# A change to a kernel

A Trainium2 kernel in raw Bass. Each change is traced through the code before it is run; then its result is given, and at the end why.

## The inputs

The reference program's inputs, by name, type and shape:

~~~text
x: float32 [16, 128, 256]
ctx_1024: float32 [16, 128, 256]
g_xattn: float32 [1]
g_ffn: float32 [1]
L0_xattn_ln_g: float32 [256]
L0_xattn_ln_b: float32 [256]
L0_xattn_cln_g: float32 [256]
L0_xattn_cln_b: float32 [256]
L0_xattn_Wq: float32 [256, 1024]
L0_xattn_Wkv: float32 [256, 128]
L0_xattn_Wo: float32 [1024, 256]
L0_xattn_Wff1: float32 [256, 2048]
L0_xattn_Wff2: float32 [1024, 256]
L0_ffn_gate_w: float32 [8, 256]
L0_ffn_up_w: float32 [8, 256, 256]
L0_ffn_up_b: float32 [8, 256]
L0_ffn_down_w: float32 [8, 256, 256]
L0_ffn_down_b: float32 [8, 256]
L0_ffn_sh_up_w: float32 [256, 256]
L0_ffn_sh_up_b: float32 [256]
L0_ffn_sh_down_w: float32 [256, 256]
L0_ffn_sh_down_b: float32 [256]
~~~

## The kernel

This version passes the check below. Parts that the changes do not touch are left out, as marked.

~~~python
from contextlib import ExitStack
import numpy as np
import concourse.bass as bass
from concourse import mybir
F32 = mybir.dt.float32
F32R = mybir.dt.float32r
I32 = mybir.dt.int32
ALU = mybir.AluOpType
ACT = mybir.ActivationFunctionType
AX = mybir.AxisListType
P = 128
NB, D = 16, 256
H, DH = 16, 64
FF = 1024
NE, HID = 8, 256
KT = D // P
NG = NB // 2
GT = 2 * P
NU = 8
NFF = FF // P
EPS = 1e-5
NEWTON = 3
LN_STEPS = 9 + 3 * NEWTON
RSQRT_GUESS = 0x5F3759DF
WO_T = H * DH // P
NEXT = ["K", "V", "QP0", "QP1"]
MIX_PRO = ["TXc", "TXx"] + NEXT
MIX_MID = ["QP2", "FF0", "FF1", "QP3", "FF2", "FF3", "FF4", "X1T", "FF5", "TXc", "FF6", "GL", "FF7",
           "TXx"] + NEXT
MIX_FIRST = [n for n in MIX_MID if n not in ("X1T", "GL")]
MIX_LAST = [n for n in MIX_MID if n not in ["TXc", "TXx"] + NEXT]
def mix_index(name, g, first, last):
    if g is None:
        return MIX_PRO.index(name)
    if first:
        return len(MIX_PRO) + MIX_FIRST.index(name)
    base = len(MIX_PRO) + len(MIX_FIRST) - len(MIX_MID)
    return g * len(MIX_MID) + (base + (MIX_LAST if last else MIX_MID).index(name))
def ln_base(call):
    return call * LN_STEPS
def mix_bank(name, g, first, last):
    if g is None or first:
        return mix_index(name, g, first, last) % 3
    return (len(MIX_PRO) + len(MIX_FIRST) + (MIX_LAST if last else MIX_MID).index(name)) % 3
CHUNKS_A = ["wkv", "wq0", "wq1", "ff1_0", "ff2_0", "wo_0", "ff1_1", "ff1_2", "ff2_1", "wo_1", "ff1_3"]
EARLY = 4
CHUNK_SLOT = {0: [4, 5], 1: [6], 3: [7], 4: [8, 9], 5: [10]}
NCA = len(CHUNKS_A)
NPOS = NE + 1
STEPS = 4
ST = 4 * P
NSTEP = NPOS * STEPS
TPS = ST // P
USE_X1T, USE_GL, USE_LT = 2, 5, 8
USE_CT = 2 * (NSTEP - 1) + 3
USE_BIAS = USE_CT + 4
USE_END = USE_BIAS + NB // 2
def down_use(step):
    if isinstance(step, int):
        return {0: 0, 1: 3, 2: 6, NSTEP - 1: USE_END}.get(step, 2 * step + 3)
    return step * 2 + 3
def program(nc, x, ctx_in, g_xattn, g_ffn, ln_g, ln_b, cln_g, cln_b, Wq, Wkv, Wo, Wff1, Wff2,
            gate_w, up_w, up_b, down_w, down_b, sh_up_w, sh_up_b, sh_down_w, sh_down_b, out):
    stack = ExitStack()
    with stack:
        def sb(name, shape, dt=F32):
            return stack.enter_context(nc.sbuf_tensor(name, shape, dt))
        def sem(name):
            return stack.enter_context(nc.semaphore(name))
# ... lines 70 to 78 left out
        stage = sb("stage", [P, 2, 1024])
        ident = sb("ident", [P, P])
        NROW = 4 + NE + 1 + NE
# ... lines 82 to 106 left out
        bn = sb("bn", [P, 6, 6])
        mean = sb("mean", [P, 6])
        var = sb("var", [P, 6])
        rt = sb("rt", [P, 6])
        ry = sb("ry", [P, 6])
        xmT = [sb("xmT_h", [P, KT, NB * P], F32R), sb("xmT_l", [P, KT, NB * P], F32R)]
        lgT = sb("lgT", [NE, NB * P])
        rio = sb("rio", [P, NB, NE])
        bias = sb("bias", [P, KT, 1])
        g1 = sb("g1", [P, NB])
        g2 = sb("g2", [P, NB])
        g3 = sb("g3", [P, NB])
        lg, ga = [t.rearrange("p (t e) -> p t e", t=NB) for t in (th[:, 0:P], th[:, P:2 * P])]
        gb, oh1 = [t.rearrange("p (t e) -> p t e", t=NB) for t in (u1[:, 0:P], u1[:, P:2 * P])]
        comb = uf[:, 0:NPOS * NB].rearrange("p (c t) -> p c t", c=NPOS)
        ring = wq_t.rearrange("p a n -> p (a n)").rearrange("p (s m k n) -> p s m k n", s=2, m=4, k=KT)
        hh = q_t.rearrange("p a m n -> p (a m n)").rearrange("p (s a m n) -> p s a m n", s=2, a=2, m=KT)
# ... lines 124 to 127 left out
        bank = [stack.enter_context(nc.psum_tensor(f"bank{i}", [P, 512], F32)) for i in range(8)]
        sc_ps, t_ps, pv_ps, out_ps, mix_ps = bank[0:2], bank[2], bank[3], bank[4], bank[5:8]
        up_ps, dn_ps = bank[0:4], bank[4:8]
        rows_in = sem("rows_in")
        gates_loaded = sem("gates_loaded")
        dbrow_in = sem("dbrow_in")
        x_in = [sem(f"x_in{g}") for g in range(NG)]
        ctx_loaded = sem("ctx_loaded")
        stage_full = [sem("stage_full0"), sem("stage_full1")]
        stage_hi = sem("stage_hi")
        w_ready = sem("w_ready")
        ident_done = sem("ident_done")
        rio_done = sem("rio_done")
        zeros_done = sem("zeros_done")
        cols_filled = sem("cols_filled")
        cols_done = sem("cols_done")
        gw_done = sem("gw_done")
# ... lines 145 to 184 left out
        hh_done = sem("hh_done")
        h_ready = sem("h_ready")
        dn_filled = sem("dn_filled")
        dn_freed = sem("dn_freed")
        written = sem("written")
        block = stack.enter_context(nc.Block())
        def chunk_split(n):
            c, src = CHUNKS_A[n], stage[:, n % 2, :]
            i = int(c[-1])
            if c.startswith("wq"):
                return src, wq[0][:, i, :], wq[1][:, i, :]
            if c.startswith("ff1"):
                w = [t.rearrange("p k (h n) -> p (k h) n", h=2)[:, :, 256 * i:256 * i + 256] for t in wf1]
                return src.rearrange("p (k n) -> p k n", k=4), w[0], w[1]
            w = [t[:, 4 * i:4 * i + 4, :] for t in (wf2 if c.startswith("ff2") else wo)]
            return src.rearrange("p (k n) -> p k n", k=4), w[0], w[1]
        def chunk_loads(n):
            s = stage[:, n % 2, :]
            if n >= NCA:
                c = n - NCA
                s = s.rearrange("p (m k n) -> p m k n", m=2, k=KT)
                pair = (sh_up_w, sh_down_w) if c == 0 else (up_w[c - 1], down_w[c - 1])
                return [(s[:, m], w.rearrange("(k p) n -> p k n", p=P)) for m, w in enumerate(pair)]
            name = CHUNKS_A[n]
            if name == "wkv":
                return [(s[:, 0:KT * P].rearrange("p (k n) -> p k n", k=KT), Wkv.rearrange("(k p) n -> p k n", p=P))]
            i = int(name[-1])
            if name.startswith("wq"):
                return [(s, Wq[i * P:(i + 1) * P, :])]
            if name.startswith("ff1"):
                src = Wff1.rearrange("(k p) (h n) -> p k h n", p=P, h=2)[:, :, :, 256 * i:256 * i + 256]
                dst = s.rearrange("p (k h n) -> p k h n", k=KT, h=2)
                return [(dst[:, k], src[:, k]) for k in range(KT)]
            w = Wff2 if name.startswith("ff2") else Wo
            return [(s.rearrange("p (k n) -> p k n", k=4), w.rearrange("(k p) n -> p k n", p=P)[:, 4 * i:4 * i + 4, :])]
        def stage_value(n):
            return 16 * sum(len(chunk_loads(m)) for m in range(n % 2, n + 1, 2))
        def halves(bank_ap, two):
            return bank_ap[:, :].rearrange("p (a n) -> p a n", a=two)
        @block.sync
        def _(sp):
            def load_x(g):
                sp.dma_start(xs[:, 2 * g:2 * g + 2, :], x[2 * g:2 * g + 2].rearrange("b p d -> p b d")
                             ).then_inc(x_in[g], 16)
            def load_ctx(g):
                if g > 0:
                    sp.wait_ge(cnorm_done, g)
                sp.dma_start(ct[:, :, :], ctx_in[2 * g:2 * g + 2].rearrange("b p d -> p b d")
                             ).then_inc(ctx_loaded, 16)
            def load_chunk(n):
                if n >= 2:
                    sp.wait_ge(w_ready, n - 1)
                for dst, src in chunk_loads(n):
                    sp.dma_start(dst, src).then_inc(stage_full[n % 2], 16)
            load_ctx(0)
            load_x(0)
            for n in range(NCA):
                load_chunk(n)
                if n == EARLY - 1:
                    for g in range(1, NG):
                        load_x(g)
                    load_ctx(1)
            for g in range(2, NG):
                load_ctx(g)
            for c in range(NPOS):
                load_chunk(NCA + c)
            for s in range(STEPS):
                sp.wait_ge(dn_freed, USE_BIAS + 2 * s + 2 if s < STEPS - 1 else USE_END + 2)
                sp.dma_start(out[TPS * s:TPS * (s + 1)].rearrange("b p d -> p b d"), xs[:, TPS * s:TPS * (s + 1), :]
                             ).then_inc(written, 16)
            sp.wait_ge(written, 16 * STEPS)
        @block.gpsimd
        def _(pool):
            pool.memset(ident[:, :], 0.0).then_inc(ident_done, 1)
            pool.wait_ge(ident_done, 1)
            pool.affine_select(out=ident[:, :], in_=ident[:, :], compare_op=ALU.not_equal, fill=1.0, base=0,
                               pattern=[[-1, P]], channel_multiplier=1).then_inc(ident_done, 1)
            def row(dst, v):
                return pool.dma_start(dst, v.rearrange("(a n) -> a n", a=1))
            for i, v in enumerate((ln_g, ln_b, cln_g, cln_b, sh_up_b)):
                row(rows[i:i + 1, :], v).then_inc(rows_in, 16)
            pool.dma_start(rows[5:5 + NE, :], up_b).then_inc(rows_in, 16)
            pool.dma_start(rows[5 + NE:NROW, :], gate_w).then_inc(rows_in, 16)
            for i, v in enumerate((g_xattn, g_ffn)):
                pool.dma_start(gates_in[:, i:i + 1], v.rearrange("(a n) -> a n", a=1).broadcast_to((P, 1))
                               ).then_inc(gates_loaded, 16)
            row(dbrow[0:1, :], sh_down_b).then_inc(dbrow_in, 16)
            pool.dma_start(dbrow[1:NPOS, :], down_b).then_inc(dbrow_in, 16)
            for e in range(NE):
                last = pool.memset(rio[:, :, e:e + 1], float(NE - e))
            last.then_inc(rio_done, 1)
            def split_lo(n):
                src, hi, lo = chunk_split(n)
                pool.wait_ge(stage_hi, n + 1)
                pool.tensor_tensor(lo, src, hi.bitcast(F32), ALU.subtract).then_inc(w_ready, 1)
            def iteration(g, first=False, last=False):
                for s in range(NU):
                    u = g * NU + s
                    pool.wait_ge(rden_done, u + 1)
                    pool.tensor_tensor(pr[:, s % 2], pr[:, s % 2],
                                       rden[:, s % 2, :].unsqueeze(2).broadcast_to((P, 4, P)),
                                       ALU.mult).then_inc(probs_ready, 1)
                    pool.wait_ge(uh_done, u + 1)
                    pool.tensor_tensor(uT[1][:, s % 2, :], uf[:, :], uT[0][:, s % 2, :].bitcast(F32),
                                       ALU.subtract).then_inc(u_ready, 1)
                    if first:
                        for n in CHUNK_SLOT.get(s, []):
                            split_lo(n)
            iteration(0, first=True)
            with pool.Fori(1, NG - 1) as g:
                iteration(g)
            iteration(NG - 1, last=True)
            for c in range(NPOS):
                n = NCA + c
                half = ring[:, c % 2]
                src = stage[:, n % 2, :].rearrange("p (m k n) -> p m k n", m=2, k=KT)
                if c == 0:
                    pool.wait_ge(mix_filled, mix_index("QP3", NG - 1, False, True) + 1)
                if c >= 2:
                    pool.wait_ge(dn_filled, down_use(STEPS * (c - 1) - 1) + 2)
                pool.wait_ge(stage_full[n % 2], stage_value(n))
                for m in range(2):
                    pool.tensor_scalar(half[:, 2 * m], src[:, m], 1.0, None, ALU.mult).then_inc(stage_hi, 1)
                pool.wait_ge(stage_hi, NCA + 2 * c + 2)
                for m in range(2):
                    done = pool.tensor_tensor(half[:, 2 * m + 1], src[:, m], half[:, 2 * m].bitcast(F32), ALU.subtract)
                done.then_inc(w_ready, 1)
        @block.scalar
        def _(act):
            act.wait_ge(gates_loaded, 32)
            act.activation(gates[:, :], gates_in[:, :], ACT.Tanh).then_inc(gates_done, 1)
            def transposed_hi(name, g, first, last, dst):
                act.wait_ge(mix_freed, mix_index(name, g, first, last) + 1)
                act.activation(dst[:, :, :], tf[:, :, :], ACT.Copy).then_inc(tfh_done, 1)
            def keys_values_hi(g, first, last):
                b = mix_ps[mix_bank("K", g, first, last)]
                act.wait_ge(mix_filled, mix_index("K", g, first, last) + 1)
                for a in range(2):
                    r = slice(DH * a, DH * a + DH)
                    done = act.activation(kz[0][r, :, a, :], b[r, 0:GT].rearrange("p (b n) -> p b n", b=2),
                                          ACT.Copy, scale=DH ** -0.5)
                done.then_inc(kh_done, 1)
                b = mix_ps[mix_bank("V", g, first, last)]
                act.wait_ge(mix_filled, mix_index("V", g, first, last) + 1)
                act.activation(vv[0][:, :, :], halves(b, 2)[:, :, 0:P], ACT.Copy).then_inc(vh_done, 1)
            def queries_hi(pair, g, first, last):
                b = mix_ps[mix_bank(f"QP{pair}", g, first, last)]
                act.wait_ge(mix_filled, mix_index(f"QP{pair}", g, first, last) + 1)
                act.activation(q[0][:, 2 * pair:2 * pair + 2, :], halves(b, 2), ACT.Copy).then_inc(qh_done, 1)
            def attended_hi(u, very_first):
                act.wait_ge(pv_filled, u + 1)
                if not very_first:
                    act.wait_ge(wo_done, u)
                v = pv_ps[:, :].rearrange("p (m a n) -> p m a n", m=2, a=2)
                for a in range(2):
                    r = slice(DH * a, DH * a + DH)
                    done = act.activation(oT[0][r, :, :], v[r, :, a, :], ACT.Copy)
                done.then_inc(oh_done, 1)
            def probs_hi(u, very_first):
                act.wait_ge(pT_filled, u + 1)
                if not very_first:
                    act.wait_ge(pv_filled, u)
                act.activation(pT[0][:, :], t_ps[:, :], ACT.Copy).then_inc(pTh_done, 1)
            def iteration(g, first=False, last=False):
                for s in range(NU + 2):
                    u = g * NU + s
                    if s >= 2:
                        attended_hi(u - 2, first and s == 2)
                    if 1 <= s <= NU:
                        act.wait_ge(mix_freed, mix_index(f"FF{s - 1}", g, first, last) + 1)
                        if not (first and s < 3):
                            act.wait_ge(ff2_done, u - 2)
                        act.activation(uT[0][:, (s - 1) % 2, :], uf[:, :], ACT.Copy).then_inc(uh_done, 1)
                    if s < NU:
                        act.wait_ge(nmax_done, u + 1)
                        if not (first and s < 2):
                            act.wait_ge(pT_filled, u - 1)
                        for h in range(4):
                            done = act.activation(pr[:, s % 2, h, :], sc_ps[s % 2][:, h * P:(h + 1) * P], ACT.Exp,
                                                  bias=nmax[:, s % 2, h:h + 1], accum_out=den[:, s % 2, h:h + 1])
                        done.then_inc(exp_done, 1)
                    if s == 0:
                        queries_hi(2, g, first, last)
                    if s == 2:
                        queries_hi(3, g, first, last)
                    if s == 6 and not last:
                        transposed_hi("TXc", g, first, last, cnT[0])
                    if 1 <= s <= NU:
                        probs_hi(u - 1, first and s == 1)
                    if s < NU:
                        b = mix_ps[mix_bank(f"FF{s}", g, first, last)]
                        act.wait_ge(mix_filled, mix_index(f"FF{s}", g, first, last) + 1)
                        if not (first and s == 0):
                            act.wait_ge(u1_done, u)
                        act.activation(th[:, :], b[:, GT:2 * GT], ACT.Tanh, scale=0.5).then_inc(tanh_done, 1)
                    if s == NU and not last:
                        transposed_hi("TXx", g, first, last, xnT[0])
                        keys_values_hi(g, first, last)
                if not last:
                    queries_hi(0, g, first, last)
                    queries_hi(1, g, first, last)
            transposed_hi("TXc", None, False, False, cnT[0])
            transposed_hi("TXx", None, False, False, xnT[0])
            keys_values_hi(None, False, False)
            queries_hi(0, None, False, False)
            queries_hi(1, None, False, False)
            iteration(0, first=True)
            with act.Fori(1, NG - 1) as g:
                iteration(g)
            iteration(NG - 1, last=True)
            def up_bias(pos):
                act.activation(bias[:, :, :], cols[:, :, bass.ds(pos + 4, 1)], ACT.Copy).then_inc(bias_done, 1)
            def hidden_hi(step, parity, pos, early=None):
                act.wait_ge(bias_done, pos + 1)
                for m in range(KT):
                    act.wait_ge(up_filled, KT * step + m + 1)
                    if early != 0:
                        act.wait_ge(h_ready, KT * step + (m - KT + 1))
                    act.activation(hf[:, m, :], up_ps[2 * parity + m][:, :], ACT.Silu,
                                   bias=bias[:, m, :]).then_inc(silu_done, 1)
                    act.wait_ge(silu_done, KT * step + m + 1)
                    if m == 0 and early not in (0, 1):
                        act.wait_ge(dn_filled, (down_use(step - 2) if early else step * 2 - 1) + 2)
                    act.activation(hh[:, parity, 0, m, :], hf[:, m, :], ACT.Copy).then_inc(hh_done, 1)
            act.wait_ge(cols_done, 1)
            up_bias(0)
# ... lines 411 to 421 left out
            for k in range(4):
                act.wait_ge(dn_filled, USE_CT + k + 1)
                act.activation(cT[0][0:NPOS, k * 512:(k + 1) * 512], dn_ps[(USE_CT + k) % 4][0:NPOS, :],
                               ACT.Copy).then_inc(cth_done, 1)
        @block.vector
        def _(dve):
            def norm_step(call, k, lo, hi, g_ctx, g_x, g_x1, after):
                c = slice(lo, hi)
                if k == 0:
# ... lines 431 to 467 left out
                done.then_inc(ln_step, 1)
            def norm_apply(call, tiles, dst, col, done):
                dve.wait_ge(ln_step, ln_base(call) + LN_STEPS)
                for i, t in enumerate(tiles):
                    last = dve.tensor_scalar(dst[:, i, :], t, mean[:, col + i:col + i + 1], ry[:, col + i:col + i + 1],
                                             ALU.subtract, ALU.mult)
                last.then_inc(done, 1)
            def x_tiles(g):
                return [xs[:, bass.ds(g * 2 + i, 1), :].rearrange("p a n -> p (a n)") for i in range(2)]
            def transposed(name, g, first, last, gn):
                isx = name == "TXx"
                dst, col = (xnT, 0) if isx else (cnT, 2)
                b = mix_ps[mix_bank(name, g, first, last)]
                n = mix_index(name, g, first, last)
                dve.wait_ge(mix_filled, n + 1)
                if isx:
                    dve.wait_ge(cnT_ready, gn + 1)
                elif g is not None:
                    dve.wait_ge(xnT_ready, gn)
                for k in range(KT):
                    done = dve.tensor_scalar(tf[:, k, :], b[:, k * GT:(k + 1) * GT], cols[:, k, col:col + 1],
                                             cols[:, k, col + 1:col + 2], ALU.mult, ALU.add)
                done.then_inc(mix_freed, 1)
                dve.wait_ge(tfh_done, gn * 2 + (2 if isx else 1))
                dve.tensor_tensor(dst[1][:, :, :], tf[:, :, :], dst[0][:, :, :].bitcast(F32), ALU.subtract
                                  ).then_inc(xnT_ready if isx else cnT_ready, 1)
            def keys_values_lo(g, first, last, gn):
                b = mix_ps[mix_bank("K", g, first, last)]
                dve.wait_ge(kh_done, gn + 1)
                for a in range(2):
                    r = slice(DH * a, DH * a + DH)
                    done = dve.scalar_tensor_tensor(
                        kz[1][r, :, a, :], b[r, 0:GT].rearrange("p (b n) -> p b n", b=2), DH ** -0.5,
                        kz[0][r, :, a, :].bitcast(F32), ALU.mult, ALU.subtract)
                done.then_inc(mix_freed, 1)
                b = mix_ps[mix_bank("V", g, first, last)]
                dve.wait_ge(vh_done, gn + 1)
                dve.tensor_tensor(vv[1][:, :, :], halves(b, 2)[:, :, 0:P], vv[0][:, :, :].bitcast(F32), ALU.subtract
                                  ).then_inc(mix_freed, 1)
            def queries_lo(pair, g, first, last, gn):
                b = mix_ps[mix_bank(f"QP{pair}", g, first, last)]
                dve.wait_ge(qh_done, gn * 4 + (pair + 1))
                dve.tensor_tensor(q[1][:, 2 * pair:2 * pair + 2, :], halves(b, 2),
                                  q[0][:, 2 * pair:2 * pair + 2, :].bitcast(F32), ALU.subtract).then_inc(mix_freed, 1)
            def split_hi(n):
                src, hi, _ = chunk_split(n)
                dve.wait_ge(stage_full[n % 2], stage_value(n))
                dve.tensor_copy(hi, src).then_inc(stage_hi, 1)
            def early_split(n):
                split_hi(n)
                src, hi, lo = chunk_split(n)
                dve.wait_ge(stage_hi, n + 1)
                dve.tensor_tensor(lo, src, hi.bitcast(F32), ALU.subtract).then_inc(w_ready, 1)
            for t in kz + gw:
                last = dve.memset(t[:].bitcast(F32), 0.0)
            last.then_inc(zeros_done, 1)
            dve.wait_ge(zeros_done, 1)
            dve.wait_ge(ctx_loaded, 16)
            dve.wait_ge(x_in[0], 16)
            for k in range(LN_STEPS):
                norm_step(0, k, 0, 4, 0, 0, None, None)
            norm_apply(0, [ct[:, i, :] for i in range(2)], xn[:, 2:4, :], 0, cnorm_done)
            norm_apply(0, x_tiles(0), xn[:, 0:2, :], 2, xnorm_done)
            dve.wait_ge(cols_filled, 1)
            dve.tensor_copy(cols[:, :, :], bank[0][:, 0:KT * NROW].rearrange("p (k n) -> p k n", k=KT)
                            ).then_inc(cols_done, 1)
            dve.wait_ge(cols_done, 1)
            dve.wait_ge(stage_full[0], stage_value(0))
            kv = stage[:, 0, 0:KT * P].rearrange("p (k a n) -> p k a n", k=KT, a=2)
            both = [(w, a, slice(DH * h, DH * h + DH)) for w, a in ((wkk, 0), (wv, 1)) for h in range(2)]
            for w, a, r in both:
                last = dve.tensor_copy(w[0][:, :, r], kv[:, :, a, :])
            last.then_inc(stage_hi, 1)
            dve.wait_ge(stage_hi, 1)
            for w, a, r in both:
                last = dve.tensor_tensor(w[1][:, :, r], kv[:, :, a, :], w[0][:, :, r].bitcast(F32), ALU.subtract)
            last.then_inc(w_ready, 1)
            transposed("TXc", None, False, False, 0)
            transposed("TXx", None, False, False, 0)
            early_split(1)
            keys_values_lo(None, False, False, 0)
            early_split(2)
            queries_lo(0, None, False, False, 0)
            queries_lo(1, None, False, False, 0)
            early_split(3)
            gate_cols = cols[:, :, 5 + NE:NROW]
            dve.tensor_copy(gw[0][:, :, 0:NE], gate_cols).then_inc(gw_done, 1)
            dve.wait_ge(gw_done, 1)
            dve.tensor_tensor(gw[1][:, :, 0:NE], gate_cols, gw[0][:, :, 0:NE].bitcast(F32), ALU.subtract
                              ).then_inc(gw_done, 1)
            def attended_lo(u):
                dve.wait_ge(oh_done, u + 1)
                v = pv_ps[:, :].rearrange("p (m a n) -> p m a n", m=2, a=2)
                for a in range(2):
                    r = slice(DH * a, DH * a + DH)
                    done = dve.tensor_tensor(oT[1][r, :, :], v[r, :, a, :], oT[0][r, :, :].bitcast(F32), ALU.subtract)
                done.then_inc(o_ready, 1)
            def x1_split(g, b):
                at = bass.ds(g * GT, GT)
                dve.tensor_scalar(xmT[0][:, :, at], halves(b, KT), 1.0, None, ALU.mult).then_inc(xmh_done, 1)
                dve.wait_ge(xmh_done, g + 1)
                return dve.tensor_tensor(xmT[1][:, :, at], halves(b, KT), xmT[0][:, :, at].bitcast(F32), ALU.subtract)
            def iteration(g, first=False, last=False):
                call = g + 1
                lo, hi = 4 if last else 0, 4 if first else 6
                at_step = 0
                def small_step():
                    nonlocal at_step
                    if at_step < LN_STEPS:
                        norm_step(call, at_step, lo, hi, None if last else g + 1, None if last else g + 1,
                                  None if first else g - 1, (xnorm_done, g + 1))
                    at_step += 1
                for s in range(NU + 2):
# ... lines 581 to 591 left out
                    if s == 0 and not first:
                        dve.wait_ge(x1_done, g)
                    small_step()
                    if s >= 2:
                        attended_lo(u - 2)
                    small_step()
                    if first:
                        for n in CHUNK_SLOT.get(s, []):
                            split_hi(n)
                    if s == 0:
                        queries_lo(2, g, first, last, g)
                    if s == 2:
                        queries_lo(3, g, first, last, g)
                    if s == 5 and not first:
                        dve.wait_ge(mix_filled, mix_index("X1T", g, first, last) + 1)
# ... lines 607 to 609 left out
                    if s == 7 and not first:
                        b = mix_ps[mix_bank("GL", g, first, last)]
                        dve.wait_ge(mix_filled, mix_index("GL", g, first, last) + 1)
                        dve.tensor_copy(lgT[:, bass.ds(g * GT - GT, GT)], b[0:NE, 0:GT]).then_inc(mix_freed, 1)
                    if s < NU:
                        dve.wait_ge(exp_done, u + 1)
# ... lines 616 to 619 left out
                    if 1 <= s <= NU:
                        dve.wait_ge(pTh_done, u)
                        dve.tensor_tensor(pT[1][:, :], t_ps[:, :], pT[0][:, :].bitcast(F32), ALU.subtract
                                          ).then_inc(pT_ready, 1)
                    small_step()
# ... lines 625 to 662 left out
            def hidden_lo(step, parity):
                for m in range(KT):
                    dve.wait_ge(hh_done, KT * step + m + 1)
                    dve.tensor_tensor(hh[:, parity, 1, m, :], hf[:, m, :], hh[:, parity, 0, m, :].bitcast(F32),
                                      ALU.subtract).then_inc(h_ready, 1)
            def add_expert(use, j, pos, first_bank):
                for half in range(2):
                    b = dn_ps[(first_bank + half) % 4]
                    dve.wait_ge(dn_filled, use + (half + 1))
                    if not (isinstance(use, int) and use == 0):
                        dve.wait_ge(dn_freed, use + half)
                    for i in range(2):
                        t = TPS * j + 2 * half + i
# ... lines 676 to 681 left out
            def link(ins):
                nonlocal k
                k += 1
                ins.then_inc(gate_step, 1)
                dve.wait_ge(gate_step, k)
# ... lines 687 to 695 left out
            dve.wait_ge(dn_filled, USE_GL + 1)
            dve.tensor_copy(lgT[:, (NG - 1) * GT:NG * GT], dn_ps[USE_GL % 4][0:NE, 0:GT]).then_inc(dn_freed, 1)
            hidden_lo(3, 1)
            add_expert(down_use(2), 2, 0, down_use(2))
            def per_tile(v):
                return v[:, :].unsqueeze(2).broadcast_to((P, NB, NE))
# ... lines 702 to 745 left out
            for n in range(4):
                dve.wait_ge(cth_done, n + 1)
                dve.tensor_tensor(cT[1][0:NPOS, n * 512:(n + 1) * 512], dn_ps[(USE_CT + n) % 4][0:NPOS, :],
                                  cT[0][0:NPOS, n * 512:(n + 1) * 512].bitcast(F32), ALU.subtract).then_inc(dn_freed, 1)
            for n in range(NB // 2):
                use = USE_BIAS + n
# ... lines 752 to 757 left out
        def _(pe):
            def matmul3(ps, wts, mov, first, last):
                pe.matmul(ps, wts[1], mov[0], start=first, stop=False, skip_group_check=True)
                pe.matmul(ps, wts[0], mov[0], start=False, stop=False, skip_group_check=True)
                return pe.matmul(ps, wts[0], mov[1], start=False, stop=last, skip_group_check=True)
            def mix(name, g, first, last):
                n = mix_index(name, g, first, last)
                if not (isinstance(n, int) and n < 3):
                    pe.wait_ge(mix_freed, n - 2)
                return mix_ps[mix_bank(name, g, first, last)]
            def transposes(b, tiles):
                for i in range(2):
                    for k in range(KT):
                        done = pe.transpose(b[:, k * GT + i * P:k * GT + (i + 1) * P], tiles[:, i, k * P:(k + 1) * P],
                                            ident[:, :])
                return done
            def norm_T(name, g, first, last, gn):
                b = mix(name, g, first, last)
                isx = name == "TXx"
                pe.wait_ge(xnorm_done if isx else cnorm_done, gn + 1)
                transposes(b, xn[:, 0:2] if isx else xn[:, 2:4]).then_inc(mix_filled, 1)
            def keys(g, first, last, gn):
                b = mix("K", g, first, last)
                pe.wait_ge(cnT_ready, gn + 1)
                for k in range(KT):
                    done = matmul3(b[:, 0:GT], [w[:, k, :] for w in wkk], [t[:, k, :] for t in cnT], k == 0, k == KT - 1)
                done.then_inc(mix_filled, 1)
            def values(g, first, last, gn):
                b = mix("V", g, first, last)
                for i in range(2):
                    for k in range(KT):
                        done = matmul3(b[:, i * GT:(i + 1) * GT], [t[:, k, i * P:(i + 1) * P] for t in cnT],
                                       [w[:, k, :].unsqueeze(1).broadcast_to((P, 2, P)) for w in wv],
                                       k == 0, k == KT - 1)
                done.then_inc(mix_filled, 1)
            def queries(pair, g, first, last, gn):
                b = mix(f"QP{pair}", g, first, last)
                pe.wait_ge(xnT_ready, gn + 1)
                for i in range(2):
                    m = 2 * pair + i
                    for k in range(KT):
                        done = matmul3(b[:, i * GT:(i + 1) * GT], [w[:, k, m * P:(m + 1) * P] for w in wq],
                                       [t[:, k, :] for t in xnT], k == 0, k == KT - 1)
                done.then_inc(mix_filled, 1)
            def logits(b, g):
                for k in range(KT):
                    done = matmul3(b[:, 0:GT], [w[:, k, :] for w in gw],
                                   [t[:, k, bass.ds(g * GT, GT)] for t in xmT], k == 0, k == KT - 1)
                return done
            def attend(u, s, very_first):
                pe.wait_ge(pT_ready, u + 1)
                if not very_first:
                    pe.wait_ge(o_ready, u)
                matmul3(pv_ps[:, :], [t[:, s % 2, :] for t in vv], [t[:, :] for t in pT], True, True
                        ).then_inc(pv_filled, 1)
            def project(u, s, last_of_group):
                pe.wait_ge(o_ready, u + 1)
                b = s % 2
                for m in range(2):
                    done = matmul3(out_ps[:, b * D:(b + 1) * D], [t[:, m, :] for t in oT],
                                   [w[:, 2 * (s // 2) + m, :] for w in wo], False, last_of_group)
                done.then_inc(wo_done, 1)
            def iteration(g, first=False, last=False):
                def chunk(n):
                    if first:
                        pe.wait_ge(w_ready, n + 1)
                for s in range(NU + 2):
                    u = g * NU + s
                    if s < NU:
                        if not (first and s < 2):
                            pe.wait_ge(exp_done, u - 1)
                        if s in (0, 2):
                            name = f"QP{s // 2}"
                            n = mix_index(name, None, False, False) if first else mix_index(name, g - 1, False, False)
                            pe.wait_ge(mix_freed, n + 1)
                        if s in (4, 6):
# ... lines 834 to 899 left out
                done = pe.transpose(bank[0][:, k * NROW:(k + 1) * NROW], rows[:, k * P:(k + 1) * P],
                                    ident[0:NROW, 0:NROW])
            done.then_inc(cols_filled, 1)
            pe.wait_ge(zeros_done, 1)
            norm_T("TXc", None, False, False, 0)
            norm_T("TXx", None, False, False, 0)
            pe.wait_ge(w_ready, 1)
            keys(None, False, False, 0)
            values(None, False, False, 0)
            pe.wait_ge(w_ready, 3)
            queries(0, None, False, False, 0)
            queries(1, None, False, False, 0)
            iteration(0, first=True)
            with pe.Fori(1, NG - 1) as g:
                iteration(g)
            iteration(NG - 1, last=True)
            def down_bank(use, bank_of):
                if not (isinstance(use, int) and use < 4):
                    pe.wait_ge(dn_freed, use - 3)
                return dn_ps[bank_of % 4]
            def up(step, parity, j, half, early):
                for m in range(KT):
                    if early is None or early >= 2:
                        pe.wait_ge(silu_done, KT * step + (m - 2 * KT + 1))
                    for k in range(KT):
                        done = matmul3(up_ps[2 * parity + m][:, :],
                                       [ring[:, half, a, k, m * P:(m + 1) * P] for a in range(2)],
                                       [t[:, k, j * ST:(j + 1) * ST] for t in xmT], k == 0, k == KT - 1)
                    done.then_inc(up_filled, 1)
            def down(step, parity, half, use, bank_of):
                pe.wait_ge(h_ready, KT * step + KT)
                for pair in range(2):
                    b = down_bank(use + pair, bank_of + pair)
                    for i in range(2):
                        t = 2 * pair + i
                        for k in range(KT):
                            done = matmul3(b[:, i * D:(i + 1) * D],
                                           [hh[:, parity, a, k, t * P:(t + 1) * P] for a in range(2)],
                                           [ring[:, half, 2 + a, k, :] for a in range(2)], k == 0, k == KT - 1)
                    done.then_inc(dn_filled, 1)
            pe.wait_ge(exp_done, NG * NU)
            pe.wait_ge(pT_ready, NG * NU)
            pe.wait_ge(o_ready, NG * NU)
            pe.wait_ge(mix_freed, len(MIX_PRO) + len(MIX_FIRST) + (NG - 2) * len(MIX_MID) + len(MIX_LAST))
            pe.wait_ge(w_ready, NCA + 1)
            up(0, 0, 0, 0, 0)
            up(1, 1, 1, 0, 1)
            pe.wait_ge(x1_done, NG)
            down(0, 0, 0, down_use(0), down_use(0))
            up(2, 0, 2, 0, 2)
            pe.wait_ge(x1norm_done, NG)
# ... lines 951 to 958 left out
            pe.wait_ge(dn_freed, USE_GL + 1)
            for t in range(NB):
                done = pe.transpose(b[:, t * NE:(t + 1) * NE], lgT[:, t * P:(t + 1) * P], ident[0:NE, 0:NE])
            done.then_inc(dn_filled, 1)
            with pe.Fori(0, NE // 2) as i:
                for j in range(2 * STEPS):
                    step = i * (2 * STEPS) + (STEPS + j)
                    if j % STEPS == 0:
                        pe.wait_ge(w_ready, i * 2 + (NCA + 2 + j // STEPS))
                    up(step, j % 2, j % STEPS, (1 + j // STEPS) % 2, None)
                    before = STEPS + j - 1
                    down(step - 1, (j + 1) % 2, (before // STEPS) % 2, i * (4 * STEPS) + down_use(before),
                         down_use(before))
            pe.wait_ge(comb_done, 1)
            for n in range(4):
# ... lines 974 to 978 left out
            pe.wait_ge(db_done, 2)
            for n in range(NB // 2):
                use = USE_BIAS + n
                b = down_bank(use, use)
# ... lines 983 to 989 left out
GATE_SHIFTED = 4
_INS = ["x", "ctx_1024", "g_xattn", "g_ffn", "L0_xattn_ln_g", "L0_xattn_ln_b", "L0_xattn_cln_g", "L0_xattn_cln_b",
# ... lines 992 to 994 left out
def kernel(**inputs):
# ... lines 996 to 999 left out
    for name in _INS:
        a = np.ascontiguousarray(inputs[name])
        arrays[f"in_{name}"] = a
        args.append(nc.dram_tensor(f"in_{name}", a.shape, mybir.dt.from_np(a.dtype), kind="ExternalInput").ap())
    args.append(nc.dram_tensor("out_x", (NB, P, D), F32, kind="ExternalOutput").ap())
# ... lines 1005 to 1008 left out
~~~

## The check

Each version is built for the chip and then run in the instruction-level simulator with its race detector on. The run must end, and the outputs must be finite and agree with the reference within bounds. A version can fail by a data race, a semaphore race, a deadlock, NaN or inf, wrong values, a read of memory that it has not written, or a refusal by the build. The simulator fills memory that was never written with NaN and refuses most reads of bytes that still belong to an earlier tile.

## Change 1, to the kernel above

~~~diff
--- before.py
+++ after.py
@@ -44,7 +44,9 @@
     return (len(MIX_PRO) + len(MIX_FIRST) + (MIX_LAST if last else MIX_MID).index(name)) % 3
 CHUNKS_A = ["wkv", "wq0", "wq1", "ff1_0", "ff2_0", "wo_0", "ff1_1", "ff1_2", "ff2_1", "wo_1", "ff1_3"]
 EARLY = 4
-CHUNK_SLOT = {0: [4, 5], 1: [6], 3: [7], 4: [8, 9], 5: [10]}
+CHUNK_SLOT = {0: [4, 5, 6], 1: [7], 2: [8], 3: [9], 4: [10]}
+LO_ON_POOL = (2, 4, 5, 6, 7, 8, 9, 10)
+NSTAGE = 4
 NCA = len(CHUNKS_A)
 NPOS = NE + 1
 STEPS = 4
@@ -110,7 +112,8 @@
         rt = sb("rt", [P, 6])
         ry = sb("ry", [P, 6])
         xmT = [sb("xmT_h", [P, KT, NB * P], F32R), sb("xmT_l", [P, KT, NB * P], F32R)]
-        lgT = sb("lgT", [NE, NB * P])
+        spare = sb("spare", [P, NB * P])
+        lgT = spare[0:NE, :]
         rio = sb("rio", [P, NB, NE])
         bias = sb("bias", [P, KT, 1])
         g1 = sb("g1", [P, NB])
@@ -133,9 +136,12 @@
         dbrow_in = sem("dbrow_in")
         x_in = [sem(f"x_in{g}") for g in range(NG)]
         ctx_loaded = sem("ctx_loaded")
-        stage_full = [sem("stage_full0"), sem("stage_full1")]
-        stage_hi = sem("stage_hi")
-        w_ready = sem("w_ready")
+        stage_full = [sem(f"stage_full{i}") for i in range(NSTAGE)]
+        kv_hi_done = sem("kv_hi_done")
+        chunk_hi_done = sem("chunk_hi_done")
+        chunk_split_done = [sem(f"chunk_split_done{n}") for n in range(NCA)]
+        ring_hi_done = sem("ring_hi_done")
+        ring_ready = sem("ring_ready")
         ident_done = sem("ident_done")
         rio_done = sem("rio_done")
         zeros_done = sem("zeros_done")
@@ -188,8 +194,11 @@
         dn_freed = sem("dn_freed")
         written = sem("written")
         block = stack.enter_context(nc.Block())
+        def buffer(n):
+            i = n % NSTAGE if n < NCA else (n - NCA) % 2
+            return (stage[:, i, :] if i < 2 else spare[:, (i - 2) * 1024:(i - 1) * 1024]), i
         def chunk_split(n):
-            c, src = CHUNKS_A[n], stage[:, n % 2, :]
+            c, (src, _) = CHUNKS_A[n], buffer(n)
             i = int(c[-1])
             if c.startswith("wq"):
                 return src, wq[0][:, i, :], wq[1][:, i, :]
@@ -199,7 +208,7 @@
             w = [t[:, 4 * i:4 * i + 4, :] for t in (wf2 if c.startswith("ff2") else wo)]
             return src.rearrange("p (k n) -> p k n", k=4), w[0], w[1]
         def chunk_loads(n):
-            s = stage[:, n % 2, :]
+            s, _ = buffer(n)
             if n >= NCA:
                 c = n - NCA
                 s = s.rearrange("p (m k n) -> p m k n", m=2, k=KT)
@@ -218,7 +227,11 @@
             w = Wff2 if name.startswith("ff2") else Wo
             return [(s.rearrange("p (k n) -> p k n", k=4), w.rearrange("(k p) n -> p k n", p=P)[:, 4 * i:4 * i + 4, :])]
         def stage_value(n):
-            return 16 * sum(len(chunk_loads(m)) for m in range(n % 2, n + 1, 2))
+            return 16 * sum(len(chunk_loads(m)) for m in range(n + 1) if buffer(m)[1] == buffer(n)[1])
+        def landed(eng, n):
+            eng.wait_ge(stage_full[buffer(n)[1]], stage_value(n))
+        def split(eng, n):
+            eng.wait_ge(chunk_split_done[n] if n < NCA else ring_ready, 1 if n < NCA else n - NCA + 1)
         def halves(bank_ap, two):
             return bank_ap[:, :].rearrange("p (a n) -> p a n", a=two)
         @block.sync
@@ -232,10 +245,12 @@
                 sp.dma_start(ct[:, :, :], ctx_in[2 * g:2 * g + 2].rearrange("b p d -> p b d")
                              ).then_inc(ctx_loaded, 16)
             def load_chunk(n):
-                if n >= 2:
-                    sp.wait_ge(w_ready, n - 1)
+                buf = buffer(n)[1]
+                before = [m for m in range(n) if buffer(m)[1] == buf]
+                if before:
+                    split(sp, before[-1])
                 for dst, src in chunk_loads(n):
-                    sp.dma_start(dst, src).then_inc(stage_full[n % 2], 16)
+                    sp.dma_start(dst, src).then_inc(stage_full[buf], 16)
             load_ctx(0)
             load_x(0)
             for n in range(NCA):
@@ -275,8 +290,8 @@
             last.then_inc(rio_done, 1)
             def split_lo(n):
                 src, hi, lo = chunk_split(n)
-                pool.wait_ge(stage_hi, n + 1)
-                pool.tensor_tensor(lo, src, hi.bitcast(F32), ALU.subtract).then_inc(w_ready, 1)
+                pool.wait_ge(chunk_hi_done, n)
+                pool.tensor_tensor(lo, src, hi.bitcast(F32), ALU.subtract).then_inc(chunk_split_done[n], 1)
             def iteration(g, first=False, last=False):
                 for s in range(NU):
                     u = g * NU + s
@@ -290,6 +305,7 @@
                     if first:
                         for n in CHUNK_SLOT.get(s, []):
                             split_lo(n)
+            split_lo(2)
             iteration(0, first=True)
             with pool.Fori(1, NG - 1) as g:
                 iteration(g)
@@ -297,18 +313,18 @@
             for c in range(NPOS):
                 n = NCA + c
                 half = ring[:, c % 2]
-                src = stage[:, n % 2, :].rearrange("p (m k n) -> p m k n", m=2, k=KT)
+                src = buffer(n)[0].rearrange("p (m k n) -> p m k n", m=2, k=KT)
                 if c == 0:
                     pool.wait_ge(mix_filled, mix_index("QP3", NG - 1, False, True) + 1)
                 if c >= 2:
                     pool.wait_ge(dn_filled, down_use(STEPS * (c - 1) - 1) + 2)
-                pool.wait_ge(stage_full[n % 2], stage_value(n))
+                landed(pool, n)
                 for m in range(2):
-                    pool.tensor_scalar(half[:, 2 * m], src[:, m], 1.0, None, ALU.mult).then_inc(stage_hi, 1)
-                pool.wait_ge(stage_hi, NCA + 2 * c + 2)
+                    pool.tensor_scalar(half[:, 2 * m], src[:, m], 1.0, None, ALU.mult).then_inc(ring_hi_done, 1)
+                pool.wait_ge(ring_hi_done, 2 * c + 2)
                 for m in range(2):
                     done = pool.tensor_tensor(half[:, 2 * m + 1], src[:, m], half[:, 2 * m].bitcast(F32), ALU.subtract)
-                done.then_inc(w_ready, 1)
+                done.then_inc(ring_ready, 1)
         @block.scalar
         def _(act):
             act.wait_ge(gates_loaded, 32)
@@ -363,6 +379,9 @@
                             done = act.activation(pr[:, s % 2, h, :], sc_ps[s % 2][:, h * P:(h + 1) * P], ACT.Exp,
                                                   bias=nmax[:, s % 2, h:h + 1], accum_out=den[:, s % 2, h:h + 1])
                         done.then_inc(exp_done, 1)
+                    if first:
+                        for n in CHUNK_SLOT.get(s, []):
+                            split_hi(n)
                     if s == 0:
                         queries_hi(2, g, first, last)
                     if s == 2:
@@ -383,9 +402,16 @@
                 if not last:
                     queries_hi(0, g, first, last)
                     queries_hi(1, g, first, last)
+            def split_hi(n):
+                src, hi, _ = chunk_split(n)
+                landed(act, n)
+                act.activation(hi, src, ACT.Copy).then_inc(chunk_hi_done, 1)
+            split_hi(1)
+            split_hi(2)
             transposed_hi("TXc", None, False, False, cnT[0])
             transposed_hi("TXx", None, False, False, xnT[0])
             keys_values_hi(None, False, False)
+            split_hi(3)
             queries_hi(0, None, False, False)
             queries_hi(1, None, False, False)
             iteration(0, first=True)
@@ -509,15 +535,10 @@
                 dve.wait_ge(qh_done, gn * 4 + (pair + 1))
                 dve.tensor_tensor(q[1][:, 2 * pair:2 * pair + 2, :], halves(b, 2),
                                   q[0][:, 2 * pair:2 * pair + 2, :].bitcast(F32), ALU.subtract).then_inc(mix_freed, 1)
-            def split_hi(n):
-                src, hi, _ = chunk_split(n)
-                dve.wait_ge(stage_full[n % 2], stage_value(n))
-                dve.tensor_copy(hi, src).then_inc(stage_hi, 1)
-            def early_split(n):
-                split_hi(n)
+            def early_lo(n):
                 src, hi, lo = chunk_split(n)
-                dve.wait_ge(stage_hi, n + 1)
-                dve.tensor_tensor(lo, src, hi.bitcast(F32), ALU.subtract).then_inc(w_ready, 1)
+                dve.wait_ge(chunk_hi_done, n)
+                dve.tensor_tensor(lo, src, hi.bitcast(F32), ALU.subtract).then_inc(chunk_split_done[n], 1)
             for t in kz + gw:
                 last = dve.memset(t[:].bitcast(F32), 0.0)
             last.then_inc(zeros_done, 1)
@@ -532,24 +553,23 @@
             dve.tensor_copy(cols[:, :, :], bank[0][:, 0:KT * NROW].rearrange("p (k n) -> p k n", k=KT)
                             ).then_inc(cols_done, 1)
             dve.wait_ge(cols_done, 1)
-            dve.wait_ge(stage_full[0], stage_value(0))
+            landed(dve, 0)
             kv = stage[:, 0, 0:KT * P].rearrange("p (k a n) -> p k a n", k=KT, a=2)
             both = [(w, a, slice(DH * h, DH * h + DH)) for w, a in ((wkk, 0), (wv, 1)) for h in range(2)]
             for w, a, r in both:
                 last = dve.tensor_copy(w[0][:, :, r], kv[:, :, a, :])
-            last.then_inc(stage_hi, 1)
-            dve.wait_ge(stage_hi, 1)
+            last.then_inc(kv_hi_done, 1)
+            dve.wait_ge(kv_hi_done, 1)
             for w, a, r in both:
                 last = dve.tensor_tensor(w[1][:, :, r], kv[:, :, a, :], w[0][:, :, r].bitcast(F32), ALU.subtract)
-            last.then_inc(w_ready, 1)
+            last.then_inc(chunk_split_done[0], 1)
             transposed("TXc", None, False, False, 0)
             transposed("TXx", None, False, False, 0)
-            early_split(1)
+            early_lo(1)
             keys_values_lo(None, False, False, 0)
-            early_split(2)
             queries_lo(0, None, False, False, 0)
             queries_lo(1, None, False, False, 0)
-            early_split(3)
+            early_lo(3)
             gate_cols = cols[:, :, 5 + NE:NROW]
             dve.tensor_copy(gw[0][:, :, 0:NE], gate_cols).then_inc(gw_done, 1)
             dve.wait_ge(gw_done, 1)
@@ -595,9 +615,6 @@
                     if s >= 2:
                         attended_lo(u - 2)
                     small_step()
-                    if first:
-                        for n in CHUNK_SLOT.get(s, []):
-                            split_hi(n)
                     if s == 0:
                         queries_lo(2, g, first, last, g)
                     if s == 2:
@@ -820,7 +837,7 @@
             def iteration(g, first=False, last=False):
                 def chunk(n):
                     if first:
-                        pe.wait_ge(w_ready, n + 1)
+                        split(pe, n)
                 for s in range(NU + 2):
                     u = g * NU + s
                     if s < NU:
@@ -903,10 +920,11 @@
             pe.wait_ge(zeros_done, 1)
             norm_T("TXc", None, False, False, 0)
             norm_T("TXx", None, False, False, 0)
-            pe.wait_ge(w_ready, 1)
+            split(pe, 0)
             keys(None, False, False, 0)
             values(None, False, False, 0)
-            pe.wait_ge(w_ready, 3)
+            split(pe, 1)
+            split(pe, 2)
             queries(0, None, False, False, 0)
             queries(1, None, False, False, 0)
             iteration(0, first=True)
@@ -941,7 +959,7 @@
             pe.wait_ge(pT_ready, NG * NU)
             pe.wait_ge(o_ready, NG * NU)
             pe.wait_ge(mix_freed, len(MIX_PRO) + len(MIX_FIRST) + (NG - 2) * len(MIX_MID) + len(MIX_LAST))
-            pe.wait_ge(w_ready, NCA + 1)
+            split(pe, NCA)
             up(0, 0, 0, 0, 0)
             up(1, 1, 1, 0, 1)
             pe.wait_ge(x1_done, NG)
@@ -964,7 +982,7 @@
                 for j in range(2 * STEPS):
                     step = i * (2 * STEPS) + (STEPS + j)
                     if j % STEPS == 0:
-                        pe.wait_ge(w_ready, i * 2 + (NCA + 2 + j // STEPS))
+                        pe.wait_ge(ring_ready, i * 2 + (2 + j // STEPS))
                     up(step, j % 2, j % STEPS, (1 + j // STEPS) % 2, None)
                     before = STEPS + j - 1
                     down(step - 1, (j + 1) % 2, (before // STEPS) % 2, i * (4 * STEPS) + down_use(before),
~~~

### Trace

**Step 1. The hunks in order.**
- Constants: `CHUNK_SLOT` becomes `{0:[4,5,6],1:[7],2:[8],3:[9],4:[10]}`; `LO_ON_POOL` and `NSTAGE = 4` are new.
- `spare` [128, 2048] F32 is added, and `lgT` becomes `spare[0:NE, :]`.
- Semaphores: four `stage_full`; `stage_hi` and `w_ready` give way to `kv_hi_done`, `chunk_hi_done`, eleven `chunk_split_done`, `ring_hi_done` and `ring_ready`.
- `buffer(n)` picks among four buffers for chunks and two for ring experts; `stage_value`, `landed` and `split` follow it.
- SP: a load waits for the split of the last chunk in the same buffer.
- Pool: `split_lo` uses the new semaphores; `split_lo(2)` comes before iteration 0; the ring loop is renamed.
- ACT: takes all `split_hi` work, 1 and 2 at the start, 3 after K and V, 4 to 10 in iteration 0.
- DVE: keeps wkv and the low parts of 1 and 3; its `split_hi` calls go.
- PE: its `w_ready` waits become per-chunk or `ring_ready` waits.

**Step 2. Space and names.** The Trainium skill's page on SBUF has all lanes share one offset, so [8, 2048] F32 already took 8192 bytes of every partition; `spare` takes the same 8192. No space grows. Semaphores net +15: out go `stage_hi`, `w_ready`, in come two more `stage_full`, eleven splits and four others. The printed names are well under 256 with that. `LO_ON_POOL` is never read in a printed line. ACT's `def split_hi` stands after `iteration` but before its first call, so the closure is bound.

**Step 3. Do buffers and counts agree?** Chunks 0 to 10 go to buffers 0,1,2,3,0,1,2,3,0,1,2. Experts c = 0 to 8 go to 0,1,0,1,...,0. Loads per chunk: wkv, wq, ff2 and wo one, ff1 two, experts two. Buffer 0 holds chunks 0, 4, 8: values 16, 32, 48; expert 0 is 80. Buffer 1 holds 1, 5, 9: 16, 32, 48; expert 1 is 80. Buffer 2 holds 2, 6, 10: 16, 48, 80. Buffer 3 holds 3, 7: 32, 64. Each wait is for the complete total, and a buffer's next DMA is issued only after `split(sp, before[-1])`. So no later DMA can fill in for an unfinished one; the Trainium skill's DMA page warns of just that filling-in, and the SP wait shuts it out.

**Step 4. Can a buffer be overwritten while ACT still reads it?** The reload waits only for the low part. But that part comes after `pool.wait_ge(chunk_hi_done, n)` or the same DVE wait, so ACT's read has ended too. For chunk 0 both DVE passes end before `chunk_split_done[0]`. For expert c ≥ 2 SP waits `ring_ready >= c - 1`, posted by Pool's last subtract. Experts 0 and 1 wait for chunks 8 and 9. Closed.

**Step 5. Does `chunk_hi_done >= n` name chunk n?** Only ACT increments it: 1, 2, 3, then 4,5,6 at s=0, 7 at 1, 8 at 2, 9 at 3, 10 at 4. The n-th increment is chunk n; ACT is strict FIFO. The low parts are 1 and 3 on DVE, 2 and 4 to 10 on Pool, each posting its own semaphore once. No second increment can meet a wait.

**Step 6. Can the prologue lock?** SP loads ctx 0, x 0 and chunks 0 to 3 with no wait, then x 1 to 7, then ctx 1 after `cnorm_done >= 1`, which DVE reaches without weights. ACT does `split_hi(1)`, `split_hi(2)`, so Pool's `split_lo(2)` (count 2) can run. ACT goes through TXc, TXx, K and V; DVE does `early_lo(1)` after the transposes. PE's `split(pe, 1)` and `split(pe, 2)` then pass. ACT's `split_hi(3)` needs only landed data, and DVE's `early_lo(3)` wants count 3, posted before ACT's `queries_hi(0)`. No cycle.

**Step 7. Can iteration 0 lock on the four buffers?** At s=0 ACT waits for chunks 4, 5, 6, whose buffers need splits 0, 1, 2, all from the prologue. At s=1 ACT first posts `uh_done` 1, then exp, then chunk 7, whose buffer needs split 3. Pool after `uh_done >= 1` splits 4, 5, 6. At s=2 ACT waits for chunk 8, which needs split 4: Pool slot 0, whose `uh_done` 1 came a slot earlier. At s=3 chunk 9 needs split 5, at s=4 chunk 10 needs split 6; both are from Pool slot 0. Chunk 7's low part follows `uh_done` 2, posted by ACT early at s=2, and no ACT wait needs it. SP's load order 4 to 10 meets the same conditions in turn. Every Pool split is at the old slot or earlier, so PE's needs are not later on Pool. Closed.

**Step 8. `spare` shared by chunks and `lgT`.** The first `lgT` write is DVE at s=7 of g=1, columns 0:256, after `mix_filled` for GL. Chunks 2, 6, 10 used columns 0:1024 and 3, 7 used 1024:2048. Does anything order Pool's last read, chunk 10 in slot 4 of g=0, before that write? Pool posts `probs_ready` and `u_ready` for slots 5 to 7 only after it, and `rden_done`/`uh_done` keep the handshake; PE consumes these before group 1's GL. Also ff1_3's own split gates FF6 if PE calls `chunk(10)`, in left-out lines. ACT's read precedes Pool's. The last DMA landed before both. Later experts never use `spare`. Each `lgT` column block is written before the final transposes read it, as the old tensor was. The base partition 0 suits PE.

**Step 9. The PE waits are no longer cumulative.** `w_ready >= n+1` implied all earlier chunks by its count; `split(pe, n)` names only chunk n. For queries, both 1 and 2 are waited for. In iteration 0, Pool splits 4 to 10 in one queue in order, so a later one still follows those. Chunk 3 is split on DVE, not Pool: FF0 needs ff1_0. The `chunk(...)` calls are left out, so whether each is named cannot be read; a call for FF0 would naturally name 3.

**Step 10. The ring.** Old count before expert c was NCA + c + 1; the new is c + 1. PE: `split(pe, NCA)` is 1; loop i=0, j=0 waits 2, j=4 waits 3; i=3, j=4 waits 9, the ninth and last increment. `ring_hi_done` 2c+2 matches two increments each. `ring` lies on `wq_t`: Pool's first write follows `mix_filled` of the last QP3, and so PE's reads and the ACT and DVE writes before them.

**Step 11. Operands.** ACT Copy from F32 SBUF to F32R is the form already used for `oT` and `q`, SBUF is legal for it, and shapes [128,1024] or [128,4,256] match on both sides. The low part subtracts whatever rounding ACT gave, so hi + lo still rebuilds the weight. Early ACT writes hit weight tensors with no earlier printed reader; aliases in left-out declarations cannot be checked.

**Step 12. Weighing.** No printed line gives a fault. The riskiest access is DVE's `lgT` write over chunk data in `spare`, closed by the GL `mix_filled` wait behind PE's use of Pool's later slots. What remains is the left-out `chunk` calls after losing the cumulative wait, which could show as a race. The forecast is a pass.

Verdict before the run: it passes the check (chance of passing: 84 in 100).

### Result

The version passed the check.

## Why change 1 passed

A near version failed with a semaphore race:

~~~text
SemaphoreRace: Activation (I-363) increments semaphore 116:chunk_hi_done from 1 to 2 and is not ordered after DVE (I-1269)'s wait for it >= 1, which can be met by DVE (I-1267) (incremented it to 1) and also by this update: on hardware the wait may pass after either.
~~~

From that version to this one:

~~~diff
--- before.py
+++ after.py
@@ -138,4 +138,5 @@
         ctx_loaded = sem("ctx_loaded")
         stage_full = [sem(f"stage_full{i}") for i in range(NSTAGE)]
+        kv_hi_done = sem("kv_hi_done")
         chunk_hi_done = sem("chunk_hi_done")
         chunk_split_done = [sem(f"chunk_split_done{n}") for n in range(NCA)]
@@ -290,5 +291,5 @@
             def split_lo(n):
                 src, hi, lo = chunk_split(n)
-                pool.wait_ge(chunk_hi_done, n + 1)
+                pool.wait_ge(chunk_hi_done, n)
                 pool.tensor_tensor(lo, src, hi.bitcast(F32), ALU.subtract).then_inc(chunk_split_done[n], 1)
             def iteration(g, first=False, last=False):
@@ -537,5 +538,5 @@
             def early_lo(n):
                 src, hi, lo = chunk_split(n)
-                dve.wait_ge(chunk_hi_done, n + 1)
+                dve.wait_ge(chunk_hi_done, n)
                 dve.tensor_tensor(lo, src, hi.bitcast(F32), ALU.subtract).then_inc(chunk_split_done[n], 1)
             for t in kz + gw:
@@ -558,6 +559,6 @@
             for w, a, r in both:
                 last = dve.tensor_copy(w[0][:, :, r], kv[:, :, a, :])
-            last.then_inc(chunk_hi_done, 1)
-            dve.wait_ge(chunk_hi_done, 1)
+            last.then_inc(kv_hi_done, 1)
+            dve.wait_ge(kv_hi_done, 1)
             for w, a, r in both:
                 last = dve.tensor_tensor(w[1][:, :, r], kv[:, :, a, :], w[0][:, :, r].bitcast(F32), ALU.subtract)
~~~

The riskiest place was the `chunk_hi_done` counter once the high-part copies moved to ACT. ACT runs `split_hi(1)` after its gate Tanh, once the chunk has landed, with nothing ordering it against DVE's wkv copies.

In the near version those copies also incremented `chunk_hi_done`, and DVE then waited for >= 1. The message shows that pair: DVE I-1267 increments to 1, DVE I-1269 waits for >= 1, and ACT I-363 increments from 1 to 2 with no order after that wait. ACT's increment could therefore stand in for DVE's own. The subtraction could then read wkv high parts not yet written (not run).

The passing version posts the wkv copies to `kv_hi_done`, which only DVE increments and only DVE waits for. `chunk_hi_done` then has one incrementer, ACT, whose n-th increment is chunk n, so the waits drop from `n + 1` to `n`. The message reports such a race: an increment that can meet a wait in place of one that it counted must be ordered after that wait or after the increments that it counted, and ACT's was ordered after neither. Before the change, DVE alone made the first eleven `stage_hi` increments, in order.

The staging buffers also close: each `stage_full` wait takes a buffer's full total, and its next load waits for the previous chunk's split.

On a chip. No chip run of this version is shown, and a pass in the simulator leaves that open.

The trace in hindsight. Step 5 decided it: "Only ACT increments it", with the n-th increment naming chunk n, is what separates this version from the near one. Step 12 named the `lgT` write as riskiest instead; the near version broke on the counter.

Step 11 is false where it says "ACT Copy from F32 SBUF to F32R is the form already used for `oT` and `q`": those read PSUM (`pv_ps` and `mix_ps`). The SBUF-source form is `uf` into `uT[0]` and `tf` into `cnT[0]`, so the legality conclusion stands. Step 7's "no ACT wait needs it", said of chunk 7's low part, holds only for ACT's waits on staged chunks: ACT's later `mix_filled` waits depend on PE's FF products, which use ff1_2. No lock follows, because `uh_done` 2 comes from ACT's slot s=2, before those waits.

Steps 8 and 9 rest on left-out PE lines, and step 2's semaphore total on left-out declarations. The pass settles, for this checker, the doubts about the `chunk` calls and weight aliases.

To carry over. When work that shares a counting semaphore moves to another engine, check that every increment that a wait does not count is still ordered after that wait or after the increments that it counts, or give the part left behind its own semaphore and recount the wait thresholds.
